# A change to a kernel

A Trainium2 kernel in raw Bass. Each change is traced through the code before it is run; then its result is given, and at the end why.

## The inputs

From the reference program:

~~~python
kernel_name = 'mk_gnn_preln_d1_gnn_r8_6da32f'
_drawn_inputs = setup_inputs
def setup_inputs(seed: int=0):
    np.random.seed(seed)
    _w = jnp.asarray
    def _rec_inputs():
        import jax
        import jax.numpy as jnp
        _gk = jax.random.key(seed)
        x = -0.0003713 + 1 * jax.random.normal(jax.random.fold_in(_gk, 1), (6250, 256), jnp.float32)
        _s = jax.random.randint(jax.random.fold_in(_gk, 2), (50000,), 0, 6250, jnp.int32)
        _d = jax.random.randint(jax.random.fold_in(_gk, 3), (50000,), 0, 6250, jnp.int32)
        _loop = jnp.arange(6250, dtype=jnp.int32)
        src = jnp.concatenate([_s, _d, _loop])
        dst = jnp.concatenate([_d, _s, _loop])
        _o = jnp.argsort(dst, stable=True)
        src = src[_o]
        dst = dst[_o]
        edge_attr_2 = -0.000414295 + 0.999828 * jax.random.normal(jax.random.fold_in(_gk, 12), (106250, 2), jnp.float32)
        node_vec1 = jax.random.uniform(jax.random.fold_in(_gk, 13), (6250, 1), jnp.float32, 0.0, 0.999957)
        return (x, src, dst, edge_attr_2, node_vec1)
    x, src, dst, edge_attr_2, node_vec1 = _rec_inputs()
    def _L0_gnn_setup():
        import jax, jax.numpy as jnp
        import numpy as np
        N_NODES = 6250
        N_EDGES = 100000
        D = 256
        EPS = 1e-08
        BN_EPS = 1e-05
        key = jax.random.key(seed)
        ks = jax.random.split(key, 11)
        return {'h': jax.random.normal(ks[0], (N_NODES, D), jnp.float32), 'eig': jax.random.normal(ks[1], (N_EDGES, 2), jnp.float32), 'snorm_n': jax.random.uniform(ks[2], (N_NODES, 1), jnp.float32), 'W1': jax.random.normal(ks[3], (2 * D, D), jnp.float32) * (1.0 / np.sqrt(2 * D)), 'b1': jnp.zeros((D,), jnp.float32), 'W2': jax.random.normal(ks[4], (4 * D, D), jnp.float32) * (1.0 / np.sqrt(4 * D)), 'b2': jnp.zeros((D,), jnp.float32), 'gamma': jnp.ones((D,), jnp.float32), 'beta': jnp.zeros((D,), jnp.float32), 'src': jax.random.randint(ks[5], (N_EDGES,), 0, N_NODES, jnp.int64 if jax.config.jax_enable_x64 else jnp.int32), 'dst': jax.random.randint(ks[6], (N_EDGES,), 0, N_NODES, jnp.int64 if jax.config.jax_enable_x64 else jnp.int32)}
    _L0_gnn_all = _L0_gnn_setup()
    _L0_gnn_in = {k: v for k, v in _L0_gnn_all.items() if k in ('W1', 'b1', 'W2', 'b2', 'gamma', 'beta')}
    del _L0_gnn_all
    return {'x': x, 'src': src, 'dst': dst, 'edge_attr_2': edge_attr_2, 'node_vec1': node_vec1, 'L0_gnn_W1': _L0_gnn_in['W1'], 'L0_gnn_b1': _L0_gnn_in['b1'], 'L0_gnn_W2': _L0_gnn_in['W2'], 'L0_gnn_b2': _L0_gnn_in['b2'], 'L0_gnn_gamma': _L0_gnn_in['gamma'], 'L0_gnn_beta': _L0_gnn_in['beta']}
def setup_inputs(seed=0):
    import zlib
    import numpy as np
    out = dict(_drawn_inputs(seed))
    spreads = {'L0_gnn_b1': (0.0, 0.292),
     'L0_gnn_b2': (0.0, 0.1),
     'L0_gnn_gamma': (1.0, 0.2),
     'L0_gnn_beta': (0.0, 0.1)}
    factors = {}
    for name, (base, spread) in spreads.items():
        noise = np.random.default_rng([zlib.crc32(name.encode()), seed]).standard_normal(out[name].shape)
        drawn = base * np.exp(spread * noise) if base else spread * noise
        out[name] = jnp.asarray(drawn.astype(out[name].dtype))
    for name, factor in factors.items():
        out[name] = (out[name] * factor).astype(out[name].dtype)
    return out
~~~

## The kernel

This version passes the check below. Parts that the changes do not touch are left out, as marked.

~~~python
from contextlib import ExitStack
import concourse.bass as bass
from concourse import mybir
F32 = mybir.dt.float32
I32 = mybir.dt.int32
U32 = mybir.dt.uint32
ALU = mybir.AluOpType
ACT = mybir.ActivationFunctionType
AX_X = mybir.AxisListType.X
P = 128
D = 256
HALVES = D // P
SUMS = 3
RUNS = 2
RUN_TILES = 2
TILES = RUNS * RUN_TILES
# ... lines 17 to 19 left out
RING = 3
GROUPS = 6
UNIT_RUNS = RING * RUNS
SUPER = 4
PARTS = HALVES + 1
# ... lines 25 to 30 stand in the diff
def build(nc, x, src, dst, eig, snorm, W1, b1, W2, b2, gamma, beta, out):
    N = x.shape[0]
    E = src.shape[0]
    tiles = -(-E // P)
    groups = -(-tiles // TILES)
    slots = groups * TILES
    all_runs = groups * RUNS
    periods, rest = divmod(groups, GROUPS)
    margin = -(-N // (groups // RING))
# ... lines 40 to 42 left out
    units = 2 * periods + 2
    per_period = GROUPS * TILES
    last_nb = N - (periods * NB - margin)
    segs = periods + 2
    seg_first = AHEAD - margin - NB
    full, tail_rows = divmod(N, P)
    supers = full // SUPER
    chunks = full + 1
# ... lines 51 to 53 left out
    assert full % SUPER == 0 and tail_rows and 0 < rest < GROUPS and periods % 2 == 0 and 0 < last_nb <= NB
    assert rows_in == full_rb + 1 and all_runs <= 512 and HALVES * NB <= 512 and margin <= P and seg_first <= 0
    assert segs % GEN_SEGS == 0 and 16 * GEN_SEGS * slots < 65536
    assert W - NB >= margin and margin + seg_first + NB > 0
    h_dram = nc.dram_tensor("h_rows", [N, D], F32).ap()
    init_dram = nc.dram_tensor("first_sums", [segs + 1, P, PLANES, NB], F32).ap()
    ctx = ExitStack()
    with ctx:
        def sb(name, shape, dt=F32):
            return ctx.enter_context(nc.sbuf_tensor(name, shape, dt))
# ... lines 64 to 67 left out
        xh = sb("xh", [P, chunks, D])
        y_t = sb("y_t", [P, HALVES, chunks * P])
        h_sb = y_t[:, :, :].rearrange("p h n -> p (h n)").rearrange("p (c n) -> p c n", n=D)
        acc = sb("acc", [P, 2, PLANES, W])
        ring = sb("ring", [P, RING * TILES, D + 1])
        grp = sb("grp", [P, D + 1])
        w1 = sb("w1", [P, 2 * HALVES, D])
        w2 = sb("w2", [P, 4 * HALVES, D])
        ident = sb("ident", [P, P])
        ones = sb("ones", [P, P])
        nodes_iota = sb("nodes_iota", [P, NB])
        small = sb("small", [P, 32])
        eps = small[:, 0:1]
# ... lines 81 to 92 left out
        edges_f = sb("edges_f", [P, 4, slots])
        edges_src = sb("edges_src", [P, slots], I32)
        idx = sb("idx", [P, 2, per_period], I32)
        sel = sb("sel", [P, 2, TILES, COLS])
        b_rows = sb("b_rows", [P, HALVES, NB])
        h_rows = sb("h_rows_sb", [P, 2, D])
        h_blk = sb("h_blk", [P, HALVES, NB])
        spread_b = sb("spread_b", [P, HALVES, NB])
        inv = sb("inv", [P, 2, NB])
        sn = sb("sn", [P, 2, NB])
        bn = sb("bn", [P, HALVES, periods + 1, 6])
        bases = sb("bases", [1, units, UNIT_RUNS], I32)
# ... lines 105 to 110 stand in the diff
        shift = sb("shift", [P, chunks])
        raw_n = rows_in * P
        raw = sb("raw", [P, 5, rows_in, P])
        raw_i = [raw[:, k].bitcast(I32) for k in (0, 1)]
        raw_f = [raw[:, k] for k in (2, 3, 4)]
        assert rows_in <= 4 * HALVES
        eig_sb = w2[:, 0:rows_in, :]
        thr = sb("thr", [P, all_runs], I32)
# ... lines 119 to 121 left out
        early_a = acc[:, 1, :, :].rearrange("p a n -> p (a n)")[:, 0:12 * (D + 1)].rearrange("p (t n) -> p t n", n=D + 1)
        early_b = flat[:, 0:16 * (D + 1)].rearrange("p (t n) -> p t n", n=D + 1)
        early_tiles = EARLY * TILES
        assert early_tiles == RING * TILES + 12 + 16
        e_mv = sb("e_mv", [P, early_tiles, 2])
        e_std = sb("e_std", [P, early_tiles])
        e_rstd = sb("e_rstd", [P, early_tiles])
        e_shift = sb("e_shift", [P, early_tiles])
        def early(t):
            if t < RING * TILES:
                return ring[:, t, :]
            if t < RING * TILES + 12:
                return early_a[:, t - RING * TILES, :]
            return early_b[:, t - RING * TILES - 12, :]
        first_in_slot = [g for k in range(RING) for g in range(EARLY, EARLY + RING) if g % RING == k]
        gen_sel = ring[:, 0:3, :].rearrange("p a n -> p (a n)")[:, 0:SUMS * NB].rearrange("p (v n) -> p v n", v=SUMS)
        gen_rows = ring[:, 4, 0:D]
# ... lines 139 to 143 left out
        group_ps = [bank[k][:, 0:D + 1] for k in (0, 1)]
# ... lines 145 to 165 left out
        acc_zeroed = sem("acc_zeroed")
        grp_consts = sem("grp_consts")
        ring_ones = sem("ring_ones")
# ... lines 169 to 171 left out
        x_loaded = sems("x_loaded", supers + 1)
# ... lines 173 to 176 left out
        h_ready = sem("h_ready")
        h_stored = sem("h_stored")
        xh_steps = sem("xh_steps")
# ... lines 180 to 184 left out
        gen_stored = sem("gen_stored")
        gen_loaded = sem("gen_loaded")
        idx_ready = sem("idx_ready")
        early_gathered = sems("early_gathered", EARLY)
        early_steps = sem("early_steps")
        early_var = sem("early_var")
        early_std = sem("early_std")
        early_inv = sem("early_inv")
        early_scale = sem("early_scale")
        early_ready = sem("early_ready")
        gathered = sems("gathered", RING)
# ... lines 196 to 200 left out
        added = sem("added")
# ... lines 202 to 223 left out
        y_turned = sem("y_turned")
        fin_ready = sem("fin_ready")
        out_stored = sem("out_stored")
        def super_of(s):
# ... lines 228 to 234 stand in the diff
            return isinstance(number, int) and number in values
        def block_of(j):
            if known(j, 0):
                return 0, margin, margin
            if known(j, periods):
# ... lines 240 to 254 stand in the diff
            period(periods, 0, rest)
            for p in range(rest, GROUPS):
                part(p, periods - 1, 1)
            for p in range(GROUPS):
                part(p, periods, 0)
        def carry_waits(engine):
            engine.sem_inc(waits_carried, 1)
        def fast(engine):
            engine.wait_ge(flag_ready, 1)
            return engine.value_load(flag[0:1, 0:1], min_val=0, max_val=1)
        block = ctx.enter_context(nc.Block())
        @block.sync
        def _(sp):
            def load_edges(a, to, loaded):
                sp.dma_start(to[:, 0:full_rb, :], a[0:full_rb * P * P].rearrange("(r t e) -> t r e", r=full_rb, t=P)
                             ).then_inc(loaded, 16)
            def load_edges_rest(a, to, loaded):
                sp.dma_start(to[0:rest_rows, full_rb, :],
                             a[full_rb * P * P:(full_rb * P + rest_rows) * P].rearrange("(t e) -> t e", e=P)
                             ).then_inc(loaded, 16)
                sp.dma_start(to[rest_rows:rest_rows + 1, full_rb, 0:tail_edges],
# ... lines 276 to 279 left out
            for s in range(supers + 1):
# ... lines 281 to 283 left out
                n, rows = super_of(s)
                sp.dma_start(xh[0:rows, super_chunks(s), :], super_rows(x, s)).then_inc(x_loaded[s], 16)
            sp.wait_ge(acc_zeroed, 1)
            sp.dma_start(init_dram[0], acc[:, 0, :, 0:NB]).then_inc(gen_stored, 16)
            for s in range(supers + 1):
                n, rows = super_of(s)
                sp.wait_ge(h_ready, s + 1)
                sp.dma_start(super_rows(h_dram, s), h_sb[0:rows, super_chunks(s), :]).then_inc(h_stored, 16)
            sp.wait_ge(h_stored, 16 * (supers + 1))
            sp.wait_ge(gen_stored, 16)
            with sp.If(fast(sp) == 0):
                with sp.Fori(0, segs) as m:
                    sp.wait_ge(gen_kept, m + 2)
                    carry_waits(sp)
                    sp.dma_start(init_dram[bass.ds(m + 1, 1), :, :, :].rearrange("a p s n -> p (a s) n"), gen_keep
                                 ).then_inc(gen_stored, 16)
                sp.wait_ge(gen_stored, 16 * (segs + 1))
                for m, to in ((0, AHEAD - NB), (1, AHEAD)):
                    sp.dma_start(acc[:, 0, :, to:to + NB], init_dram[m + 1]).then_inc(gen_loaded, 16)
            sp.nop()
            sp.wait_ge(tables_set, 1)
            for w, to in ((W1, w1), (W2, w2)):
                sp.dma_start(to[:, :, :], w.rearrange("(k p) n -> p k n", p=P)).then_inc(w_loaded, 16)
            def load_acc(m, b, to):
                at = sp.value_load(seg_at[0:1, m:m + 1] if isinstance(m, int) else seg_at[0:1, bass.ds(m, 1)],
                                   min_val=0, max_val=segs)
                sp.dma_start(acc[:, b, :, to:to + NB],
                             init_dram[bass.ds(at, 1), :, :, :].rearrange("a p s n -> p (a s) n")).then_inc(acc_loaded[b], 16)
            def load_rows(j, b):
                start, _, w = block_of(j)
                if not known(j, 0):
                    sp.wait_ge(h_turned, j)
                    carry_waits(sp)
                if w == NB:
                    sp.dma_start(h_rows[0:margin, :, :], h_dram[bass.ds(start, NB), :].rearrange("(c p) n -> p c n", c=2)
# ... lines 319 to 322 left out
                        sp.dma_start(h_rows[0:n, c, :], h_dram[start + c * margin:start + c * margin + n, :]
                                     ).then_inc(rows_loaded, 16)
                if not known(j, 0, 1):
                    sp.wait_ge(blk_done, j - 1)
# ... lines 327 to 333 stand in the diff
                        sp.wait_ge(passed, RING + GROUPS)
                        load_acc(2, 1, AHEAD)
                    elif not known(k, periods):
                        sp.wait_ge(acc_shifted, k)
                        carry_waits(sp)
                        load_acc(k + 2, 1 - b, AHEAD)
            edge_loop(sp, group, lambda p, j, b: None)
            for s in range(supers + 1):
                n, rows = super_of(s)
                sp.wait_ge(fin_ready, s + 1)
                sp.dma_start(super_rows(out, s), xh[0:rows, super_chunks(s), :]).then_inc(out_stored, 16)
            sp.wait_ge(out_stored, 16 * (supers + 1))
        @block.gpsimd
        def _(pool):
# ... lines 348 to 350 left out
            pool.memset(ident[:, :], 0.0).then_inc(consts, 1)
            pool.memset(ones[:, :], 1.0).then_inc(consts, 1)
            pool.memset(eps[:, :], NORM_EPS).then_inc(consts, 1)
            pool.wait_ge(consts, 3)
            pool.affine_select(out=ident[:, :], in_=ident[:, :], compare_op=ALU.not_equal, fill=1.0, base=0,
                               pattern=[[-1, P]], channel_multiplier=1).then_inc(consts, 1)
            pool.iota(nodes_iota[:, :].bitcast(I32), [[1, NB]], base=0, channel_multiplier=0).then_inc(consts, 1)
            paired = periods * GROUPS * RUNS
            pool.iota(thr[:, 0:paired], [[NB, periods], [0, GROUPS * RUNS]], base=-margin,
                      channel_multiplier=0).then_inc(thresholds, 1)
            pool.iota(thr[:, paired:all_runs], [[0, all_runs - paired]], base=periods * NB - margin,
                      channel_multiplier=0).then_inc(thresholds, 1)
            pool.iota(seg_gen[:, :], [[1, segs]], base=1, channel_multiplier=0).then_inc(thresholds, 1)
            pool.memset(ring[:, :, D], 1.0).then_inc(ring_ones, 1)
            pool.memset(early_a[:, :, D], 1.0).then_inc(early_ones, 1)
            pool.wait_ge(src_loaded, 16 * 3)
            pool.tensor_copy(raw_f[0], raw_i[0]).then_inc(edges_float, 1)
            def gather_early(g):
                for t in range(g * TILES, (g + 1) * TILES):
                    pool.indirect_dma_start(
                        out=early(t)[:, 0:D], out_offset=None, in_=x,
                        in_offset=bass.IndirectOffsetOnAxis(ap=edges_src[:, t:t + 1].bitcast(U32), axis=0),
                    ).then_inc(early_gathered[g], 16)
            pool.wait_ge(edges_copied, -(-rows_in // 4))
            for g in range(2 * RING):
# ... lines 376 to 385 left out
            pool.memset(early_b[:, :, D], 1.0).then_inc(early_ones, 1)
            for g in range(2 * RING, EARLY):
                gather_early(g)
            pool.wait_ge(h_stored, 16 * (supers + 1))
            with pool.If(fast(pool) == 0):
                for c in range(segs // GEN_SEGS):
                    with pool.Fori(0, GEN_SEGS * slots) as i:
# ... lines 393 to 396 left out
                        pool.indirect_dma_start(
                            out=gen_rows, out_offset=None, in_=h_dram,
                            in_offset=bass.IndirectOffsetOnAxis(ap=gen_idx.bitcast(U32), axis=0),
                        ).then_inc(gen_gathered[c], 16)
                pool.wait_ge(gen_kept, segs + 1)
# ... lines 402 to 409 stand in the diff
                if q == 0 or known(g, EARLY):
                    pool.wait_ge(idx_ready, k)
                pool.wait_ge(passed, g - EARLY + 2 + RING if known(g, EARLY, EARLY + 1) else 1 + RING if known(g, EARLY + 2) else g + 1)
                carry_waits(pool)
                for t in range(TILES):
                    pool.indirect_dma_start(
                        out=ring[:, q % RING * TILES + t, 0:D], out_offset=None, in_=h_dram,
                        in_offset=bass.IndirectOffsetOnAxis(
                            ap=idx[:, b, q * TILES + t:q * TILES + t + 1].bitcast(U32), axis=0),
                    ).then_inc(gathered[q % RING], 16)
            edge_loop(pool, group, lambda p, j, b: None)
        @block.tensor
        def _(pe):
            pe.wait_ge(consts, 5)
            fill = 0
            for a in range(3):
                pe.wait_ge(edges_float, a + 1)
                for first in range(0, rows_in, 4):
                    if fill >= 4:
                        pe.wait_ge(edges_copied, fill - 3)
                    for r in range(first, min(first + 4, rows_in)):
                        rows = min(P, slots - r * P)
                        last = pe.transpose(bank[fill % 4][:, (r - first) * P:(r - first) * P + rows],
                                            raw_f[a][0:rows, r, :], ident[0:rows, 0:rows])
# ... lines 434 to 441 left out
            with pe.If(fast(pe) == 0):
                pe.sem_inc(gen_summed, 1)
                def gen_tile(c, i, first, last):
# ... lines 445 to 447 left out
                    for h in range(HALVES):
                        rows = gen_rows[:, h * P:(h + 1) * P]
                        pe.matmul(bank[2 * h][:, 0:2 * NB], rows, gen_sel[:, 0:2, :].rearrange("p v n -> p (v n)"),
                                  start=first, stop=last, skip_group_check=True)
                        pe.matmul(bank[2 * h + 1][:, 0:NB], rows, gen_sel[:, 2, :], start=first, stop=last,
# ... lines 453 to 457 left out
                for c in range(segs // GEN_SEGS):
                    with pe.Fori(0, GEN_SEGS) as m:
                        pe.wait_ge(gen_kept, m + (c * GEN_SEGS + 1))
                        carry_waits(pe)
                        gen_tile(c, m * slots, True, False)
                        with pe.Fori(1, slots - 1) as t:
# ... lines 464 to 469 stand in the diff
                g = k * GROUPS + q
                if not known(g, 0, 1):
                    pe.wait_ge(grp_kept, g - 1)
                pe.wait_ge(sel_ready, g + 1)
                was_early = isinstance(g, int) and g < EARLY
                if was_early:
                    pe.wait_ge(early_ready, g + 1)
                    if g == RING:
                        pe.wait_ge(early_ones, 1)
                    if g == 2 * RING:
                        pe.wait_ge(early_ones, 2)
                else:
                    pe.wait_ge(gathered[q % RING], 16 * TILES * (2 * k + (q // RING + 1 - first_in_slot[q % RING] // RING)))
                for i in range(RUN_TILES):
                    for u in range(RUNS):
                        t = u * RUN_TILES + i
                        last = pe.matmul(group_ps[q % 2][u * COLS:(u + 1) * COLS, :], sel[:, q % 2, t, :],
                                         early(g * TILES + t) if was_early else ring[:, q % RING * TILES + t, :],
                                         start=(i == 0), stop=(i == RUN_TILES - 1), tile_position=(0, u * COLS), skip_group_check=True)
                last.then_inc(passed, 1)
            def turn_group(g, k):
                pe.wait_ge(grp_kept, g + 1)
                if not known(g, 0):
                    pe.wait_ge(added, RUNS * g - (RUNS - 1))
                to = turned_ps[k]
                for h in range(HALVES):
                    pe.transpose(to[:, h * P:(h + 1) * P], grp[:, h * P:(h + 1) * P], ident[:, :])
                pe.matmul(to[:, HALVES * P:PARTS * P], grp[:, D:D + 1].to_broadcast([P, P]), ident[:, :], start=True, stop=True,
                          skip_group_check=True).then_inc(grp_turned, 1)
            def dense(to, weights, c, of, w, start, stop):
                for ho in range(HALVES):
                    for h in range(HALVES):
                        last = pe.matmul(to[:, ho, 0:w], weights[:, c * HALVES + h, ho * P:(ho + 1) * P], of[:, h, :],
# ... lines 503 to 512 left out
            def product(p, j, b):
# ... lines 514 to 517 left out
                if p == 0:
                    if not known(j, 0):
                        pe.wait_ge(diff_ready, j)
                    pe.wait_ge(rows_loaded, 16 * (j + 1 + (w > margin and w < NB)))
                    for h in range(HALVES):
                        for c in range(-(-w // margin)):
                            n = min(margin, w - c * margin)
                            last = pe.transpose(feat_ps[:, h, c * margin:c * margin + n],
                                                h_rows[0:n, c, h * P:(h + 1) * P], ident[0:n, 0:n])
                    last.then_inc(h_turned, 1)
                if p == 1:
                    if known(j, 0):
# ... lines 530 to 532 left out
                if p == 2:
                    if known(j, periods):
                        pe.wait_ge(added, all_runs)
                    else:
                        pe.wait_ge(added, (j + 1) * (RUNS * GROUPS))
                    a_product(0)
                    a_product(1)
                if p == 3:
                    pe.wait_ge(b_ready, j + 1)
                    a_product(2)
                    if not known(j, 0):
# ... lines 544 to 547 left out
                    add_out(1, sums_of[0], w, None)
                if p == 5:
                    pe.wait_ge(val_ready, 2 * j + 2)
                    add_out(2, sums_of[1], w, None)
# ... lines 552 to 558 stand in the diff
                    turn_group(g - 1, (q + 1) % 2)
                if known(g, groups - 1):
                    turn_group(g, q % 2)
            def product_and_last(p, j, b):
                if p == 0 and not known(j, 0):
# ... lines 564 to 570 stand in the diff
                n, rows = super_of(s)
                pe.wait_ge(y_ready, s + 1)
# ... lines 573 to 582 stand in the diff
            act.dma_start(eig_sb[:, 0:full_rb, :],
                          eig[0:full_rb * P * P, :].rearrange("(r t e) k -> t r (e k)", r=full_rb, t=P)
                          ).then_inc(eig_loaded, 16)
            act.wait_ge(edges_cleared, 3)
# ... lines 587 to 592 left out
            for v, to in ((b1, b1_t), (b2, b2_t), (gamma, gamma_t), (beta, beta_t)):
                act.dma_start(to[:, :], v.rearrange("(h p) -> p h", p=P)).then_inc(small_loaded, 16)
            act.wait_ge(consts, 5)
            def root(s):
                n, rows = super_of(s)
                act.wait_ge(var_ready, s + 1)
                act.activation(std[0:rows, super_chunks(s)], mv[0:rows, super_chunks(s), 1], ACT.Sqrt, bias=eps[0:rows, :]
                               ).then_inc(std_ready, 1)
            def normal(s):
                n, rows = super_of(s)
                act.wait_ge(scale_ready, s + 1)
                for c in range(s * SUPER, s * SUPER + n):
                    last = act.activation(h_sb[0:rows, c, :], xh[0:rows, c, :], ACT.Relu, bias=shift[0:rows, c:c + 1],
                                          scale=rstd[0:rows, c:c + 1])
                last.then_inc(h_ready, 1)
            def take_edges(a, to):
                for i, first in enumerate(range(0, rows_in, 4)):
                    fill = a * (-(-rows_in // 4)) + i
                    m = min(4 * P, slots - first * P)
# ... lines 612 to 617 stand in the diff
                if s == 4:
                    take_edges(1, edges_f[:, DST, :])
                if s == 6:
                    take_edges(2, edges_f[:, W_, :])
                    act.wait_ge(edges_copied, 3 * (-(-rows_in // 4)))
# ... lines 623 to 646 stand in the diff
                act.activation(grp[:, :], group_ps[q % 2], ACT.Copy).then_inc(grp_kept, 1)
            def part(p, j, b):
                start, off, w = block_of(j)
                if p == 0:
                    act.wait_ge(h_turned, j + 1)
                    if not known(j, 0):
# ... lines 653 to 655 left out
                if p == 1:
                    if not known(j, periods):
                        act.wait_ge(added, (j + 1) * (RUNS * GROUPS))
                        if not known(j, 0):
# ... lines 660 to 662 left out
                    for h in range(HALVES):
                        last = act.activation(b_rows[:, h, 0:w], feat_ps[:, h, 0:w], ACT.Identity, bias=b1_t[:, h:h + 1])
                    last.then_inc(b_ready, 1)
                if p == 5:
# ... lines 667 to 675 stand in the diff
            act.wait_ge(bn_ready, 1)
            for s in range(supers + 1):
                n, rows = super_of(s)
                m = slice(s * SUPER * P, s * SUPER * P + (n - 1) * P + rows)
                for h in range(HALVES):
                    last = act.activation(y_t[:, h, m], y_t[:, h, m], ACT.Relu, bias=bn_shift[:, h:h + 1],
                                          scale=bn_scale[:, h:h + 1])
                last.then_inc(y_ready, 1)
        @block.vector
        def _(dve):
# ... lines 686 to 701 left out
            def take_records():
# ... lines 703 to 707 left out
                link(dve.scalar_tensor_tensor(out=mask[1], in0=rel, scalar=float(WINDOW - 1), in1=mask[0],
                                              op0=ALU.is_le, op1=ALU.mult))
                link(dve.tensor_reduce(count[:, 0:1], mask[1], AX_X, ALU.add))
            def cast_votes():
# ... lines 712 to 714 left out
                link(dve.scalar_tensor_tensor(out=base_in, in0=base_rel, scalar=float(W - WINDOW), in1=base_thr,
                                              op0=ALU.is_le, op1=ALU.mult))
                link(dve.tensor_reduce(count[:, 1:2], base_in, AX_X, ALU.add))
                dve.tensor_tensor(vote, count[:, 0:1], count[:, 1:2], ALU.add).then_inc(voted, 1)
                dve.tensor_copy(bases[:, :, :].rearrange("p a k -> p (a k)")[:, 0:all_runs], base_rel[0:1, :]
                                ).then_inc(bases_set, 1)
            def set_flag():
# ... lines 722 to 727 stand in the diff
                dve.wait_ge(x_loaded[s], 16)
                for c in range(n):
                    last = dve.bn_stats(st[0:rows, c, :], xh[0:rows, s * SUPER + c, :])
                last.then_inc(ln_steps, 1)
            def inverse(s):
                n, rows = super_of(s)
                dve.wait_ge(std_ready, s + 1)
                dve.reciprocal(rstd[0:rows, super_chunks(s)], std[0:rows, super_chunks(s)]).then_inc(prep, 1)
                chained[0] += 1
            def variance(s):
                n, rows = super_of(s)
                dve.wait_ge(ln_steps, s + 1)
                for c in range(n):
                    last = dve.bn_aggr(mv[0:rows, s * SUPER + c, :], stats[0:rows, s % 2, c, :])
                last.then_inc(var_ready, 1)
            def offset(s):
                n, rows = super_of(s)
                dve.wait_ge(prep, chained[0])
                dve.wait_ge(var_ready, s + 1)
                dve.scalar_tensor_tensor(out=shift[0:rows, super_chunks(s)], in0=mv[0:rows, super_chunks(s), 0], scalar=-1.0,
                                         in1=rstd[0:rows, super_chunks(s)], op0=ALU.mult, op1=ALU.mult).then_inc(scale_ready, 1)
            for s in range(supers + 1):
# ... lines 750 to 756 left out
                    set_consts()
                if s == 5:
                    take_records()
                if s == 7:
# ... lines 761 to 766 stand in the diff
            with dve.If(fast(dve) == 0):
                steps = 4
                dve.wait_ge(ring_ones, 1)
# ... lines 770 to 777 stand in the diff
                dve.tensor_copy(seg_at[:, :], seg_gen[:, :])
                dve.tensor_single_scalar(gen_nodes, nodes_iota[:, :], float(seg_first - NB), ALU.add).then_inc(gen_steps, 1)
                with dve.Fori(0, segs) as m:
                    n0 = m * slots
                    dve.wait_ge(gen_steps, m * (slots * steps + 1) + 1)
                    dve.wait_ge(gen_summed, n0 + 1)
                    dve.tensor_single_scalar(gen_nodes, gen_nodes, float(NB), ALU.add).then_inc(gen_steps, 1)
                    with dve.Fori(0, slots) as t:
# ... lines 786 to 788 left out
                        dve.tensor_copy(gen_idx, edges_src[:, bass.ds(t, 1)]).then_inc(gen_steps, 1)
                        dve.tensor_copy(gen_words[:, REL + 2:REL + 4], edges_f[:, ABS_W:W_ + 1, bass.ds(t, 1)].rearrange(
                            "p v t -> p (v t)")).then_inc(gen_steps, 1)
                        dve.tensor_copy(gen_words[:, 0:1], edges_f[:, DST, bass.ds(t, 1)]).then_inc(gen_steps, 1)
# ... lines 793 to 796 left out
                        dve.tensor_scalar(gen_sel[:, 1, :], gen_sel[:, 0, :], gen_words[:, REL + 2:REL + 3], None, ALU.mult)
                        dve.tensor_scalar(gen_sel[:, 2, :], gen_sel[:, 0, :], gen_words[:, REL + 3:REL + 4], None, ALU.mult
                                          ).then_inc(gen_sel_ready, 1)
                    dve.wait_ge(gen_summed, n0 + (slots + 1))
                    dve.wait_ge(gen_stored, 16 * m + 16)
# ... lines 802 to 811 left out
            dve.sem_inc(tables_set, 1)
            base_regs = [[dve.alloc_register(f"base{u}_{r}") for r in range(UNIT_RUNS)] for u in (0, 1)]
            def window(q, u):
                return dve.snap(base_regs[q // RING][q % RING * RUNS + u], min_val=0, max_val=W - WINDOW)
            def stage(k, b, n):
                dve.tensor_copy(idx[:, b, 0:n], edges_src[:, bass.ds(k * per_period, n)]).then_inc(idx_ready, 1)
            def select(k, q):
                g = k * GROUPS + q
                dve.wait_ge(passed, g + RING - 1)
                at = bass.ds(g * TILES, TILES)
                s = sel[:, q % 2, :, 0:SEL].rearrange("p t (v n) -> p t v n", v=SUMS)
                dve.tensor_tensor(s[:, :, 0, :], nodes_iota[:, 0:WINDOW].unsqueeze(1).to_broadcast([P, TILES, WINDOW]),
                                  rel[:, at].unsqueeze(2).to_broadcast([P, TILES, WINDOW]), ALU.is_equal).then_inc(sel_steps, 1)
                dve.wait_ge(sel_steps, g + 1)
                dve.tensor_tensor(s[:, :, 1:SUMS, :], s[:, :, 0:1, :].to_broadcast([P, TILES, 2, WINDOW]),
                                  edges_f[:, ABS_W:W_ + 1, at].rearrange("p v t -> p t v").unsqueeze(3).to_broadcast(
                                      [P, TILES, 2, WINDOW]), ALU.mult).then_inc(sel_ready, 1)
            def add(g, q, b):
                dve.wait_ge(grp_turned, g + 1)
                turned = turned_ps[q % 2].rearrange("p (h u c) -> p h u c", h=PARTS, u=RUNS)
                for u in range(RUNS):
# ... lines 833 to 835 left out
                    to = acc[:, b, :, nodes].rearrange("p (v h) n -> p v h n", v=SUMS)
# ... lines 837 to 842 left out
            def value(v, spread, inverse_of, j, n, to, w):
# ... lines 844 to 849 left out
                return dve.tensor_tensor(to, spread_b[:, :, 0:w],
                                         inverse_of.unsqueeze(1).to_broadcast([P, HALVES, w]), ALU.mult)
            def finish(j, b):
                start, off, w = block_of(j)
                nodes = bass.ds(start, w)
                dve.wait_ge(sn_loaded[b], 16 * (j // 2 + 1) if isinstance(j, int) else 8 * (j + (2 - b)))
                dve.wait_ge(out_done, j + 1)
                if known(j, 0):
                    dve.wait_ge(h_stored, 16 * (supers + 1))
                for h in range(HALVES):
                    last = dve.scalar_tensor_tensor(out=y_t[:, h, nodes], in0=out_ps[:, h, 0:w], scalar=b2_t[:, h:h + 1],
                                                    in1=sn[:, b, 0:w], op0=ALU.add, op1=ALU.mult)
                step(j, STEPS, last)
                for h in range(HALVES):
                    last = dve.bn_stats(bn[:, h, bass.ds(j, 1), :].rearrange("p a k -> p (a k)"), y_t[:, h, nodes])
                last.then_inc(blk_done, 1)
            def part(p, j, b):
                start, off, w = block_of(j)
                to = [acc[:, b, v * PARTS:v * PARTS + HALVES, off:off + w] for v in range(SUMS)]
                deg, weight_abs, weight = [acc[:, b, v * PARTS + HALVES, off:off + w] for v in range(SUMS)]
                inv_deg, inv_abs = inv[:, 0, 0:w], inv[:, 1, 0:w]
                if p == 1:
                    if known(j, periods):
                        dve.wait_ge(added, all_runs)
                    else:
                        dve.wait_ge(added, (j + 1) * (RUNS * GROUPS))
                    if not known(j, 0):
                        finish(j - 1, 1 - b)
                    if not known(j, 0):
                        dve.wait_ge(diff_ready, j)
                    dve.tensor_single_scalar(inv_deg, deg, 1.0, ALU.max)
                    step(j, 1, dve.tensor_single_scalar(inv_abs, weight_abs, SUM_EPS, ALU.add))
                    dve.reciprocal(inv[:, :, 0:w], inv[:, :, 0:w]).then_inc(rows_ready, 1)
                if p == 2:
                    dve.wait_ge(rows_ready, j + 1)
                    dve.wait_ge(b_ready, j + 1)
                    value(0, deg, inv_deg, j, 2, to[0], w).then_inc(val_ready, 1)
                if p == 3:
                    value(1, weight_abs, inv_abs, j, 4, to[1], w).then_inc(val_ready, 1)
# ... lines 889 to 927 stand in the diff
                    dve.reg_load(base_regs[q // RING][0:n], bases[0:1, bass.ds(a, 1), 0:n].rearrange("p a k -> p (a k)"))
                if q >= 2:
                    if q == 2:
                        if not known(k, 0):
                            dve.wait_ge(acc_shifted, k)
                            dve.wait_ge(acc_loaded[b], 16 * ((k + b) // 2) if isinstance(k, int) else 8 * (k + b))
                    add(k * GROUPS + q - 2, q - 2, b)
                elif not known(k, 0):
                    add(k * GROUPS + q - 2, GROUPS + q - 2, 1 - b)
                if known(k, periods) and q == rest - 1:
                    for m in (q - 1, q):
                        add(k * GROUPS + m, m, b)
                else:
# ... lines 941 to 955 stand in the diff
            chain = [0]
            def bn_link(ins):
                chain[0] += 1
                ins.then_inc(bn_steps, 1)
                dve.wait_ge(bn_steps, chain[0])
            dve.wait_ge(blk_done, periods + 1)
            for h in range(HALVES):
                last = dve.bn_aggr(bn_mv[:, h, :], bn[:, h, :, :].rearrange("p a k -> p (a k)"))
            last.then_inc(bn_var, 1)
            dve.wait_ge(bn_root, 1)
            bn_link(dve.reciprocal(bn_std, bn_std))
# ... lines 967 to 973 stand in the diff
                for c in range(0, n, 2):
                    m = min(2, n)
                    to = xh[0:rows, s * SUPER + c:s * SUPER + c + m, :]
                    last = dve.tensor_tensor(to, to, bank[2 * (s % 4) + c // 2][0:rows, 0:m * D].rearrange(
                        "p (c n) -> p c n", c=m), ALU.add)
# ... lines 979 to 996 left out
~~~

## The check

Each version is built for the chip and then run in the instruction-level simulator with its race detector on. The run must end, and the outputs must be finite and agree with the reference within bounds. A version can fail by a data race, a semaphore race, a deadlock, NaN or inf, wrong values, a read of memory that it has not written, or a refusal by the build. The simulator fills memory that was never written with NaN and refuses most reads of bytes that still belong to an earlier tile.

## Change 1, to the kernel above

~~~diff
--- before.py
+++ after.py
@@ -25,6 +25,9 @@
 PLANES = SUMS * PARTS
 GEN_SEGS = 4
 EARLY = 10
+LEAD = 6
+ADDING = 24
+EARLY_BESIDE = {5: 0, 7: 1, 8: 2, 9: 3, 10: 4, 11: 5}
 REL, DST, ABS_W, W_ = 0, 1, 2, 3
 NORM_EPS = 1e-5
 SUM_EPS = 1e-8
@@ -105,6 +108,7 @@
         seg_at = sb("seg_at", [1, segs], I32)
         seg_gen = sb("seg_gen", [1, segs], I32)
         stats = sb("stats", [P, 2, SUPER, 6])
+        early_stats = sb("early_stats", [P, 2, TILES, 6])
         mv = sb("mv", [P, chunks, 2])
         std = sb("std", [P, chunks])
         rstd = sb("rstd", [P, chunks])
@@ -228,7 +232,7 @@
             return (SUPER, P) if s < supers else (1, tail_rows)
         def super_rows(t, s):
             n, rows = super_of(s)
-            return t[s * SUPER * P:s * SUPER * P + (n - 1) * P + rows, :].rearrange("(c p) n -> p c n", c=n)
+            return t[s * SUPER * P:s * SUPER * P + (n - 1) * P + rows, :].rearrange("(p c) n -> p c n", c=n)
         def super_chunks(s):
             return slice(s * SUPER, s * SUPER + super_of(s)[0])
         def known(number, *values):
@@ -240,15 +244,18 @@
                 return periods * NB - margin, 0, last_nb
             return j * NB - margin, 0, NB
         def edge_loop(engine, group, part):
-            def period(k, b, n):
+            def period(k, b, n, adds_residual=False):
                 for q in range(n):
-                    group(k, b, q)
+                    group(k, b, q, adds_residual)
                     if not known(k, 0):
                         part(q, k - 1, 1 - b)
             period(0, 0, GROUPS)
             period(1, 1, GROUPS)
-            period(2, 0, GROUPS)
-            with engine.Fori(0, (periods - 4) // 2) as i:
+            period(2, 0, GROUPS, True)
+            with engine.Fori(0, (ADDING - 2) // 2) as i:
+                period(2 * i + 3, 1, GROUPS, True)
+                period(2 * i + 4, 0, GROUPS, True)
+            with engine.Fori((ADDING - 2) // 2, (periods - 4) // 2) as i:
                 period(2 * i + 3, 1, GROUPS)
                 period(2 * i + 4, 0, GROUPS)
             period(periods - 1, 1, GROUPS)
@@ -327,7 +334,7 @@
                     carry_waits(sp)
                 sp.dma_start(sn[:, b, 0:w], snorm[bass.ds(start, w), :].rearrange("n k -> k n").to_broadcast([P, w])
                              ).then_inc(sn_loaded[b], 16)
-            def group(k, b, q):
+            def group(k, b, q, adds_residual):
                 if q == 2:
                     load_rows(k, b)
                     if known(k, 0):
@@ -402,8 +409,7 @@
                 pool.memset(ring[:, :, D], 1.0).then_inc(ring_ones, 1)
                 pool.wait_ge(ring_ones, 2)
             pool.nop()
-            pool.sem_inc(ring_ones, 1)
-            def group(k, b, q):
+            def group(k, b, q, adds_residual):
                 g = k * GROUPS + q
                 if isinstance(g, int) and g < EARLY:
                     return
@@ -464,6 +470,7 @@
                             gen_tile(c, m * slots + t, False, False)
                         gen_tile(c, m * slots + (slots - 1), False, True)
                 pe.wait_ge(gen_kept, segs + 1)
+                pe.wait_ge(ring_ones, 2)
             pe.nop()
             pe.sem_inc(passed, RING)
             def sum_group(k, q):
@@ -552,7 +559,7 @@
                 if p == GROUPS:
                     pe.wait_ge(abs_ready, j + 1)
                     add_out(3, sums_of[2], w, out_done)
-            def group(k, b, q):
+            def group(k, b, q, adds_residual):
                 g = k * GROUPS + q
                 sum_group(k, q)
                 if not known(g, 0):
@@ -564,7 +571,7 @@
                     product(GROUPS, j - 1, 1 - b)
                 product(p, j, b)
             pe.wait_ge(grp_consts, 2)
-            pe.wait_ge(ring_ones, 2)
+            pe.wait_ge(ring_ones, 1)
             edge_loop(pe, group, product_and_last)
             product(GROUPS, periods, 0)
             for s in range(supers + 1):
@@ -573,10 +580,10 @@
                 if s >= 4:
                     pe.wait_ge(fin_ready, s - 3)
                 for c in range(n):
-                    m = (s * SUPER + c) * P
+                    m = s * SUPER * P + c
                     for h in range(HALVES):
                         last = pe.transpose(bank[2 * (s % 4) + c // 2][0:rows, c % 2 * D + h * P:c % 2 * D + (h + 1) * P],
-                                            y_t[:, h, m:m + rows], ident[:, :])
+                                            y_t[:, h, m:m + n * (rows - 1) + 1:n], ident[:, :])
                 last.then_inc(y_turned, 1)
         @block.scalar
         def _(act):
@@ -612,6 +619,16 @@
                     act.wait_ge(edges_turned, fill + 1)
                     act.activation(to[:, first * P:first * P + m], bank[fill % 4][:, 0:m], ACT.Copy
                                    ).then_inc(edges_copied, 1)
+            def early_root(g):
+                at = slice(g * TILES, (g + 1) * TILES)
+                act.wait_ge(early_var, g + 1)
+                act.activation(e_std[:, at], e_mv[:, at, 1], ACT.Sqrt, bias=eps[:, :]).then_inc(early_std, 1)
+            def early_normal(g):
+                act.wait_ge(early_scale, g + 1)
+                for t in range(g * TILES, (g + 1) * TILES):
+                    row = early(t)[:, 0:D]
+                    last = act.activation(row, row, ACT.Relu, bias=e_shift[:, t:t + 1], scale=e_rstd[:, t:t + 1])
+                last.then_inc(early_ready, 1)
             take_edges(0, edges_src)
             for s in range(supers + 1):
                 root(s)
@@ -623,24 +640,19 @@
                     act.activation(edges_f[:, ABS_W, :], edges_f[:, W_, :], ACT.Abs).then_inc(edges_copied, 1)
                 if s:
                     normal(s - 1)
+                if s in EARLY_BESIDE:
+                    g = EARLY_BESIDE[s]
+                    early_root(g)
+                    if g:
+                        early_normal(g - 1)
             normal(supers)
             act.wait_ge(small_loaded, 64)
-            def early_root(g):
-                at = slice(g * TILES, (g + 1) * TILES)
-                act.wait_ge(early_var, g + 1)
-                act.activation(e_std[:, at], e_mv[:, at, 1], ACT.Sqrt, bias=eps[:, :]).then_inc(early_std, 1)
-            def early_normal(g):
-                act.wait_ge(early_scale, g + 1)
-                for t in range(g * TILES, (g + 1) * TILES):
-                    row = early(t)[:, 0:D]
-                    last = act.activation(row, row, ACT.Relu, bias=e_shift[:, t:t + 1], scale=e_rstd[:, t:t + 1])
-                last.then_inc(early_ready, 1)
-            def group(k, b, q):
+            def group(k, b, q, adds_residual):
                 g = k * GROUPS + q
-                if isinstance(g, int) and g + 1 < EARLY:
-                    early_normal(g + 1)
-                    if g + 2 < EARLY:
-                        early_root(g + 2)
+                if isinstance(g, int) and g + LEAD - 1 < EARLY:
+                    early_normal(g + LEAD - 1)
+                    if g + LEAD < EARLY:
+                        early_root(g + LEAD)
                 act.wait_ge(passed, g + RING + 1)
                 if not known(g, 0):
                     act.wait_ge(grp_turned, g)
@@ -667,9 +679,6 @@
                     act.wait_ge(diff_ready, j + 1)
                     diff = acc[:, b, 2 * PARTS:2 * PARTS + HALVES, off:off + w]
                     act.activation(diff, diff, ACT.Abs).then_inc(abs_ready, 1)
-            early_root(0)
-            early_root(1)
-            early_normal(0)
             edge_loop(act, group, part)
             act.wait_ge(bn_var, 1)
             act.activation(bn_std, bn_mv[:, :, 1], ACT.Sqrt, bias=eps[:, :]).then_inc(bn_root, 1)
@@ -722,6 +731,24 @@
                 dve.wait_ge(vote_sum, 1)
                 link(dve.tensor_single_scalar(ok, bank[7][:, 0:1], float(E + P * all_runs), ALU.is_equal))
                 dve.tensor_copy(flag[:, :], ok).then_inc(flag_ready, 1)
+            def early_statistics(g):
+                st = early_stats[:, g % 2]
+                dve.wait_ge(early_gathered[g], 16 * TILES)
+                for t in range(TILES):
+                    last = dve.bn_stats(st[:, t, :], early(g * TILES + t)[:, 0:D])
+                last.then_inc(early_steps, 1)
+                dve.wait_ge(early_steps, g + 1)
+                for t in range(TILES):
+                    last = dve.bn_aggr(e_mv[:, g * TILES + t, :], st[:, t, :])
+                last.then_inc(early_var, 1)
+            def early_offset(g):
+                at = slice(g * TILES, (g + 1) * TILES)
+                dve.wait_ge(early_std, g + 1)
+                dve.reciprocal(e_rstd[:, at], e_std[:, at]).then_inc(early_inv, 1)
+                dve.wait_ge(early_var, g + 1)
+                dve.wait_ge(early_inv, g + 1)
+                dve.scalar_tensor_tensor(out=e_shift[:, at], in0=e_mv[:, at, 0], scalar=-1.0, in1=e_rstd[:, at],
+                                         op0=ALU.mult, op1=ALU.mult).then_inc(early_scale, 1)
             def statistics(s):
                 n, rows = super_of(s)
                 st = stats[:, s % 2]
@@ -761,6 +788,11 @@
                     cast_votes()
                 if s == 9:
                     set_flag()
+                if s in EARLY_BESIDE:
+                    g = EARLY_BESIDE[s]
+                    early_statistics(g)
+                    if g:
+                        early_offset(g - 1)
             inverse(supers)
             offset(supers)
             dve.wait_ge(edges_copied, 3 * (-(-rows_in // 4)) + 1)
@@ -770,8 +802,7 @@
                 dve.sem_inc(gen_kept, 1)
                 dve.memset(rel, -1.0)
                 dve.wait_ge(bases_set, 1)
-                for g in range(2 * RING):
-                    dve.wait_ge(early_gathered[g], 16 * TILES)
+                dve.wait_ge(early_ready, LEAD - 1)
                 dve.wait_ge(early_ones, 1)
                 dve.memset(bases[:, :, :], 0)
                 dve.wait_ge(gen_stored, 16)
@@ -889,39 +920,18 @@
                 if p == 4:
                     step(j, 8, value(2, weight, inv_abs, j, 6, to[2], w))
                     dve.tensor_tensor(to[2], to[2], h_blk[:, :, 0:w], ALU.subtract).then_inc(diff_ready, 1)
-            def add_residual(s):
-                n, rows = super_of(s)
-                dve.wait_ge(h_ready, s + 1)
-                to = xh[0:rows, super_chunks(s), :]
-                dve.tensor_tensor(to, to, h_sb[0:rows, super_chunks(s), :], ALU.add).then_inc(xh_steps, 1)
-            def early_statistics(g):
-                st = stats[:, g % 2]
-                dve.wait_ge(early_gathered[g], 16 * TILES)
-                for t in range(TILES):
-                    last = dve.bn_stats(st[:, t, :], early(g * TILES + t)[:, 0:D])
-                last.then_inc(early_steps, 1)
-                dve.wait_ge(early_steps, g + 1)
-                for t in range(TILES):
-                    last = dve.bn_aggr(e_mv[:, g * TILES + t, :], st[:, t, :])
-                last.then_inc(early_var, 1)
-            def early_offset(g):
-                at = slice(g * TILES, (g + 1) * TILES)
-                dve.wait_ge(early_std, g + 1)
-                dve.reciprocal(e_rstd[:, at], e_std[:, at]).then_inc(early_inv, 1)
-                dve.wait_ge(early_var, g + 1)
-                dve.wait_ge(early_inv, g + 1)
-                dve.scalar_tensor_tensor(out=e_shift[:, at], in0=e_mv[:, at, 0], scalar=-1.0, in1=e_rstd[:, at],
-                                         op0=ALU.mult, op1=ALU.mult).then_inc(early_scale, 1)
-            half = (supers + 1) // 2
-            residual_at = {1: [[0], [half], [1], [half + 1], [2], [half + 2]],
-                           2: [[3], [half + 3], [4], [half + 4], [5], [half + 5, supers]]}
-            assert supers == 2 * half
-            def group(k, b, q):
+            def add_residual(c):
+                rows = tail_rows if known(c, full) else P
+                to = xh[0:rows, bass.ds(c, 1), :]
+                dve.tensor_tensor(to, to, h_sb[0:rows, bass.ds(c, 1), :], ALU.add).then_inc(xh_steps, 1)
+            half = full // 2
+            assert ADDING == half and full == 2 * half
+            def group(k, b, q, adds_residual):
                 g = k * GROUPS + q
-                if isinstance(g, int) and g + 1 < EARLY:
-                    early_offset(g + 1)
-                    if g + 2 < EARLY:
-                        early_statistics(g + 2)
+                if isinstance(g, int) and g + LEAD - 1 < EARLY:
+                    early_offset(g + LEAD - 1)
+                    if g + LEAD < EARLY:
+                        early_statistics(g + LEAD)
                 if q % RING == 0:
                     n = min(RING, rest - q) * RUNS if known(k, periods) else UNIT_RUNS
                     a = 2 * k + q // RING
@@ -941,15 +951,18 @@
                     select(k, q + 1)
                 if q == 2 and not known(k, 0, 1, periods):
                     stage(k + 1, 1 - b, rest * TILES if known(k, periods - 1) else per_period)
-                if known(k, 1, 2):
-                    for s in residual_at[k][q]:
-                        add_residual(s)
+                if q == 0:
+                    if known(k, 2):
+                        dve.wait_ge(h_ready, supers + 1)
+                    if adds_residual:
+                        add_residual(k - 2)
+                        add_residual(k + (half - 2))
+                    if known(k, periods - 1):
+                        for c in (half - 1, full - 1, full):
+                            add_residual(c)
             stage(1, 1, per_period)
             stage(2, 0, per_period)
             dve.wait_ge(small_loaded, 64)
-            early_statistics(0)
-            early_statistics(1)
-            early_offset(0)
             select(0, 0)
             edge_loop(dve, group, part)
             finish(periods, 0)
@@ -967,7 +980,7 @@
             bn_link(dve.tensor_tensor(bn_scale, bn_std, gamma_t[:, :], ALU.mult))
             bn_link(dve.tensor_tensor(bn_shift, bn_mv[:, :, 0], bn_scale, ALU.mult))
             dve.tensor_tensor(bn_shift, beta_t[:, :], bn_shift, ALU.subtract).then_inc(bn_ready, 1)
-            dve.wait_ge(xh_steps, supers + 1)
+            dve.wait_ge(xh_steps, full + 1)
             for s in range(supers + 1):
                 n, rows = super_of(s)
                 dve.wait_ge(y_turned, s + 1)
~~~

### Trace

1. Hunks in order.
 - Constants LEAD=6, ADDING=24, EARLY_BESIDE.
 - New SBUF tile `early_stats` [P,2,4,6], 192 bytes per partition.
 - `super_rows` goes from "(c p)" to "(p c)", affecting x loads, `h_dram` stores and `out` stores.
 - `edge_loop` passes `adds_residual` and splits one Fori into two.
 - All five `group` functions gain a parameter.
 - Pool loses `sem_inc(ring_ones, 1)`; PE waits `ring_ones` ≥2 only in its slow branch and ≥1 after it.
 - Final transposes read `y_t` with step n.
 - ACT and DVE move early groups 0..5 (roots and statistics) and 0..4 (normals and offsets) beside the supers; the rest run LEAD ahead.
 - The slow DVE branch waits `early_ready` ≥5 instead of six `early_gathered`.
 - `add_residual` goes by chunk, spread over periods; the last `xh_steps` wait becomes full+1.

2. Constants. N=6250 gives full=48, tail_rows=106, supers=12, chunks=49. E=106250 gives 831 tiles, groups=208, slots=832, periods=34, rest=4, margin=91. NB's definition is left out; `h_rows` takes NB rows as "(c p)" with c=2 and p=margin, so NB=182, and last_nb=6250-6097=153. half=24, so `ADDING == half and full == 2 * half` holds.

3. Does the new row order agree everywhere? Partition p, chunk s*4+c now holds node 512s+4p+c in `xh` and `h_sb`. `h_dram` is stored through the same `super_rows`, so its row numbers stay node numbers and the gathers see the right rows. `y_t` columns are nodes from `finish`. The transpose for chunk c reads `m = s * SUPER * P + c` with step 4, 128 columns: node 512s+c+4p goes to output partition p, matching `xh`. For s=11, c=3 the end is 5635+509=6144, inside 6272. For s=12, n=1: columns 6144..6249, 106 of them. The ACT Relu before it covers the same node range under `y_ready` s+1. Values agree.

4. Which periods add which chunks? `period(2, 0, GROUPS, True)` gives k=2; the first Fori runs i=0..10, k=3..24; the second runs i=11..14, k=25..32; then 33 and 34. At q=0 of k=2..24 the chunks are k-2 = 0..22 and k+22 = 24..46. At k=33 the line `for c in (half - 1, full - 1, full)` adds 23, 47, 48. That is 46+3=49 increments, equal to `wait_ge(xh_steps, full + 1)`. In the Fori the largest chunk is 46, so `rows` = P is right, and 48 arrives as an int and takes 106.

5. `h_sb` is a view of `y_t`. Does `finish` overwrite a chunk before it is added? `finish(j)` runs in period j+2 at q=1, through `part(1, j+1)`. It writes flat columns ending at 182j+91 and at 6272+182j+91=6363+182j. Chunk c occupies 256c..256c+255.
 - k=2: chunks 0 and 24 are added at q=0, covering up to 256 and 6144..6399. `finish(0)` writes 0..90 and 6272..6362. Covered.
 - k=14, j=12: added up to 256*13=3328 and 6144+3328=9472; writes end at 2275 and 8547. Covered.
 - k=24 onward: added through 22 and 46, boundaries 5888 and 12032. The last finish before chunk 23 is needed is in k=33, j=31, ending at 5733 and 12005, and by then 23, 47, 48 were added at q=0 anyway. j=30 ends at 5551 and 11823.
 - Chunk 23 (5888..6143) lies below 6272, so the upper half's writes never reach it. Lower-half writes reach chunk 24 at the end, long after k=2.
 The margin at k=33 is 27 columns, and no chunk is lost.

6. Is that read-then-write also ordered by completion on DVE? Between them, `part(1, k-1)` waits `added` ≥ 12k. The last of those increments comes from `add(k*6-1)`, issued in group(k, q=1) after the q=0 residual. The Trainium skill's VectorE queue is strict FIFO, so this wait follows the residual's read. For j=0, `finish` also waits `h_stored` 16*13, so the stores from `h_sb` are done.

7. Is `h_sb` finished by ACT before the first residual? The per-super `h_ready` waits are gone; `if known(k, 2): dve.wait_ge(h_ready, supers + 1)` stands before the first add, and k=2 is an int period outside the loops. It also orders ACT's last reads of `xh`. Later additions follow it on the same engine.

8. Early pipeline order. DVE: s=5 statistics(0); s=7 statistics(1), offset(0); up to s=11 statistics(5), offset(4). Then group g does offset(g+5), g=0..4, and statistics(g+6), g=0..3, ending at offset 9 and statistics 9. ACT mirrors it: root(5), normal(4) at s=11, then normal(5), root(6) in group 0. Increments stay in order 0..9 for each semaphore, so `early_ready` ≥ g+1 on PE keeps its meaning.

9. Can ACT and DVE block each other? At s=7 DVE's offset(0) needs `early_std` 1, made by ACT at s=5. ACT's s=7 root(1) needs `early_var` 2, which DVE gives before offset(0). ACT's normal(0) then needs offset(0). In group 0, DVE offset(5) needs root(5) from s=11; ACT normal(5) needs that offset. Each need points to earlier work. Statistics(6) in group 0 needs `early_gathered[6]`, which Pool issues before its `h_stored` wait; some Pool lines before it are left out, but the diff does not touch them. The first PE sums need only normals already queued.

10. Do the moved reads find data? Groups 0..2 are `ring` and 3..5 `early_a`, each read after its `early_gathered[g]` ≥64. Normals write columns 0:D in place, while Pool's memset takes column D. `eps` is covered by `act.wait_ge(consts, 5)`, above the loop. `early_stats` no longer shares `stats`, which matters because super statistics now interleave with early ones; reuse after g+2 is on DVE and behind the g+1 `early_steps` waits. e_mv of group g is read by ACT only after `early_var` g+1.

11. `ring_ones`. Fast branch: only the first memset raises it, to 1; PE's `wait_ge(ring_ones, 1)` passes. Slow branch: Pool's second memset makes 2, and PE's wait sits inside its slow branch. No printed waiter needs a third increment.

12. Slow branch: DVE overwrites `ring` as gen_sel. Could ACT still be normalizing there? Normals 0..4 are all of ACT's prologue, and `early_ready` ≥5 covers groups 0..2 in `ring`. Normal(5) touches `early_a` only. Statistics(5) already waited for the sixth gather. The rel = -1 memset makes early sums zero, so lost ring contents do not matter.

13. Build legality: every `group` takes four arguments and `period` passes four. The residual operands are SBUF fp32 with a dynamic middle index, like others in DVE code; both inputs start at partition 0. The transposed operand keeps 128 partitions, with step 4 in the free dimension, as later dims may. Growth of 192 bytes is small. Extra registers in the first loop cannot be counted from the printed lines.

14. Weighing: no fault found. The riskiest access is the late residual read of `h_sb` under `finish`; the q=0 placement and the k=33 line close it. The forecast is a pass, with leftover risk in register use or a refused stepped slice.

Verdict before the run: it passes the check (chance of passing: 86 in 100).

### Result

The version failed with a data race.

~~~text
RaceCondition: Single-core race (core 0)
WRITE(acc) without proper synchronization with prior op READ(acc) that updates gen_stored to 16, but this WRITE only waited on gen_stored >= 0. The prior op is SDMA packets on HWDGE queue of SP (qSPDynamicHW) engines 0,1,2,3,4,5,6,7,8,9,10,11,12,13,14,15 (#19 on engine 0).
Prior Instruction I-73 :  SP DMACopy wait:S[acc_zeroed]>=1 out=[dt.float32@first_sums_set:[[182, 1152], [1, 1], [1, 182]]] in=[dt.float32@acc_set:[[7128, 128], [396, 9], [1, 182]]] queue=qSPDynamicHW mode=Copy oob_is_err=True cce_op=AluOpType.bypass single_packet=False ant_dge_precooked=False  update:S[gen_stored]+=16
Current Instruction I-4592 : DVE TensorTensor out=[dt.float32@acc_set:R[DVE_tmp_4595][[7128, 128], [396, 9], [1, 21]]] in=[dt.float32@acc_set:R[DVE_tmp_4595][[7128, 128], [396, 9], [1, 21]], dt.float32@bank6_set:[[512, 128], [21, 3], [128, 3], [1, 21]]] op=AluOpType.add  update:S[added]++1
~~~

## Trying a fix

The message sets DVE I-4592, an `add` writing `acc`, against SP I-73, the copy of `acc[:, 0, :, 0:NB]` to `init_dram[0]` that raises `gen_stored` to 16. The write knows only `gen_stored` >= 0. Before the change, Pool ran `pool.sem_inc(ring_ones, 1)` after `h_stored` reached 208, and PE needed `ring_ones` >= 2 before its first sum. The h stores follow I-73 on SP's rings, so their writes came after its read, and `passed`, `grp_kept` and `grp_turned` carried that to `add`. Removing this increment and lowering PE's wait to 1 cut the only such path in the fast branch. The repair must give DVE the copy's completion before its first `add`. One wait before `edge_loop` covers every add and leaves PE's early start intact; restoring the increment would not.

~~~diff
--- before.py
+++ after.py
@@ -964,4 +964,5 @@
             stage(2, 0, per_period)
             dve.wait_ge(small_loaded, 64)
+            dve.wait_ge(gen_stored, 16)
             select(0, 0)
             edge_loop(dve, group, part)
~~~

DVE reaches its first `add` only after `gen_stored` >= 16, which is the full count of I-73. SP issues that copy from `acc_zeroed` alone, so no cycle arises. Later increments in the slow branch follow SP's own wait for 16 and cannot race with this one. `finish` and Pool's gathers keep their `h_stored` waits. The remaining risk is another ordering in left-out lines that also rested on the dropped increment, or a fault in the respread residual adds; a pass is likelier. Chance of passing: 83 in 100.

The patched version passed the check.

The run confirms that the wait on `gen_stored` orders every `add` after the `init_dram[0]` copy, in the simulator only, since the patched version was not run on a chip. It cures the fault without restoring PE's dependence on the h stores. DVE may now wait for the copy before `select(0, 0)`. PE's first sum waits for `sel_ready`, which that `select` raises, so PE can be held until the copy is done too, and "leaves PE's early start intact" was too strong. "SP issues that copy from `acc_zeroed` alone" is partly a guess: lines 276 to 279 and 281 to 283, ahead of it on SP, are left out.

## Why change 1 failed

What protected `acc` before the change was Pool's `pool.wait_ge(h_stored, 16 * (supers + 1))`, carried to PE by the deleted increment. It worked because, within one ring, a later packet's write comes after an earlier packet's read, and the twelve full h stores use the same 16 engines as the copy. The deciding rule is the DMA page's in the Trainium skill: only the full increment of 16 says that a DMA is done; for the copy's read, the full increment of later DMAs on the same rings, as of the h stores, served too. After the change, the first `add` had neither that wait nor the order through the h stores. A chip has the same unordered pair. If the copy is late, non-zero sums can enter `init_dram[0]`, but DVE overtaking it there is not run.

The trace in hindsight. Step 11 went wrong in what it drew from a true count: "No printed waiter needs a third increment." It counted values of `ring_ones` and assumed that the semaphore ordered only the memset of column D. Listing the waits ahead of the deleted increment would have shown what else PE's wait for 2 carried.

Step 6 came close: it noted that `finish` waits `h_stored` for j=0. That wait stands in period 2, while the first `add` runs in period 0. No step visited `add` against the `init_dram[0]` store. The store's lines are printed; part of `add` is left out, but its `to = acc[:, b, :, nodes]` is printed.

The period counts, chunk ranges and early-group order in steps 4, 5 and 8 hold. Step 14's "no fault found" falls with step 11. The patched version passed with those parts of the change in place.

To carry over. When a change removes a semaphore increment or lowers a wait, list every wait that stood before that increment on its engine, and check each later access that relied on them, against DMA reads and writes of the same buffer too.
